# A change to a kernel

A Trainium2 kernel in raw Bass. Each change is traced through the code before it is run; then its result is given, and at the end why.

## The kernel

This version passes the check below. Parts that the changes do not touch are left out, as marked.

~~~python
from contextlib import ExitStack
import concourse.bass as bass
# ... lines 3 to 8 stand in the diff
def gnn_kernel(nc, a, out):
    N, D = a["x"].shape
    E = a["src"].shape[0]
    NW, WN = 20, 125
    GT, TE = 5, 128
    GE = GT * TE
    NG = E // GE
    RING = 5
    assert NW * WN == N and NG * GE == E and NG % RING == 0 and NG <= 128
    R = a["L2_gnn_weight"].shape[0]
    H, HD = a["L3_gnn_a_src"].shape
    DH = D + H
    D1 = a["L1_gnn_W1"].shape[1]
    KD, KH = D // 128, D1 // 128
    NC, CN = 5, N // 5
    EPS = 1e-5
    BIG = 1e30
# ... lines 26 to 28 left out
    with ExitStack() as ctx:
        def sb(name, shape, dt=F32):
            return ctx.enter_context(nc.sbuf_tensor(name, shape, dt))
        def sem(name):
# ... lines 33 to 38 stand in the diff
        acc = sb("acc", [WN, NW, DH])
        stats = sb("stats", [WN, NW, 6])
        mean_var = sb("mean_var", [WN, NW, 2])
        rstd = sb("rstd", [WN, NW])
        shift = sb("shift", [WN, NW])
        stage = sb("stage", [128, RING * GT * (DH + D)])
        rows = stage[:, 0:RING * GT * DH].rearrange("p (r j c) -> p r j c", r=RING, j=GT)
        attr = stage[:, RING * GT * DH:].rearrange("p (r j c) -> p r j c", r=RING, j=GT)
        src_idx = sb("src_idx", [128, NG + RING, GT], I32)
        rel_idx = sb("rel_idx", [128, NG + RING, GT], I32)
        dst_f = sb("dst_f", [128, NG, GT])
        slot = sb("slot", [128, RING, GT], I32)
        spans = sb("spans", [1, 2, NG], I32)
        src_f = sb("src_f", [128, NG, GT])
        onehot = sb("onehot", [128, GT, WN])
# ... lines 54 to 64 stand in the diff
        s_dst = sb("s_dst", [WN, NW, H])
        run_max = sb("run_max", [WN, NW, H])
# ... lines 67 to 73 stand in the diff
        xt_out = hT[0:WN, :, 0:R * D]
        hh_out = sb("hh_out", [WN, 2, DH])
        prod = sb("prod", [WN, 2, D])
# ... lines 77 to 90 left out
        mv1 = sb("mv1", [128, KH, 2])
        sc1 = sb("sc1", [128, 2, KH])
        st2 = sb("st2", [128, KD, NC, 6])
# ... lines 94 to 106 stand in the diff
        s_std = [sem(f"std_ready{l}") for l in range(5)]
        s_rstd = [sem(f"rstd_ready{l}") for l in range(5)]
        s_h = [sem(f"h_ready{l}") for l in range(4)]
        s_table = [sem(f"table_written{l}") for l in range(2)]
        s_x_new = {l: sem(f"x_new{l}") for l in (2, 3)}
        s_xt = [sem(f"xt_written{b}") for b in range(2)]
        s_hh = [sem(f"hh_written{b}") for b in range(2)]
        s_zero = [sem(f"acc_zero{l}") for l in range(4)]
        s_slot = [sem(f"slot_ready{l}") for l in range(4)]
        s_rows = [[sem(f"rows_gathered{l}_{b}") for b in range(RING)] for l in range(4)]
        s_attr = [sem(f"attr_loaded{b}") for b in range(RING)]
        s_onehot = [sem(f"onehot_ready{l}") for l in range(4)]
        s_sum = [sem(f"group_summed{l}") for l in range(4)]
        s_add, s_relu = sem("rows_added"), sem("rows_relu")
        s_nb, s_nt, s_ntc, s_mm, s_ev = ([sem(f"{n}{l}") for l in range(4)] for n in
                                         ("nodes_staged", "nodes_transposed", "nodesT_ready", "product_ready", "product_taken"))
        s_oht, s_ohtc, s_diag, s_spread, s_ref, s_back, s_arg, s_exp, s_msg, s_dec, s_dexp = (
            sem(n) for n in ("onehot_turned", "onehot_t_ready", "diag_ready", "scores_spread", "node_ref_ready",
                             "refs_at_edges", "exponent_ready", "exp_ready", "msg_ready", "decay_ready", "decay_exp"))
        s_z1p, s_z1, s_st1, s_sd1, s_bn, s_z1n = (sem(n) for n in ("z1_product", "z1_ready", "z1_stats", "z1_std", "bn_ready", "z1_normed"))
        s_z2p, s_z2, s_g = sem("z2_product"), sem("z2_ready"), sem("graph_sums_wanted")
# ... lines 128 to 133 stand in the diff
            return v.rearrange("(a d) -> a d", a=1).broadcast_to([n, v.shape[0]])
        def pairs(eng, step):
            for b in range(2):
                step(0, b, True)
            with eng.Fori(1, NW // 2) as i:
                for b in range(2):
                    step(i, b, False)
        def rings(eng, step):
# ... lines 142 to 154 stand in the diff
                self.eng, self.reg = eng, eng.alloc_register(f"visits_{nc.next_id()}")
                eng.reg_mov(self.reg, 0)
            def next(self):
                self.eng.reg_add(self.reg, self.reg, 1)
                return self.eng.snap(self.reg, min_val=1, max_val=self.most)
# ... lines 160 to 163 left out
        def _(sp):
            for i, n in enumerate(("dst", "src", "edge_type_8")):
                sp.dma_start(raw[:, i, :], a[n].rearrange("(g e) -> g e", e=GE)).then_inc(s_edges, 16)
# ... lines 167 to 178 left out
            loads += [(v2[:, i, :], a["L1_gnn_" + n].rearrange("(k p) -> p k", p=128))
                      for i, n in enumerate(("b2", "ln_w", "ln_b", "gn_w", "gn_b", "gn_ms"))]
            assert len(loads) == WEIGHT_LOADS
# ... lines 182 to 187 stand in the diff
            sp.dma_start(h_table[1].rearrange("(w p) d -> p w d", p=WN), h[:]).then_inc(s_table[1], 16)
            attr_h = a["edge_attr_256"].rearrange("(g j p) d -> g p j d", j=GT, p=TE)
            for b in range(RING):
                sp.dma_start(attr[:, b, :, :], attr_h[b, :, :, :]).then_inc(s_attr[b], 16)
            with sp.Fori(0, NG // RING - 1) as i:
                for b in range(RING):
                    sp.wait_ge(s_add, RING * i + b + 1)
# ... lines 195 to 197 left out
            sp.wait_ge(s_z2p, KD * NC)
# ... lines 199 to 202 left out
            def store_xt(i, b, first):
                sp.wait_ge(s_ev[2], R // 2 * (2 * i + b + 1))
# ... lines 205 to 208 left out
            def store_hh(i, b, first):
                sp.wait_ge(s_ev[3], 2 * i + b + 1)
# ... lines 211 to 216 stand in the diff
        @block.gpsimd
        def _(pool):
            nc.gpsimd.memset(ident[:], 0.0)
# ... lines 220 to 232 stand in the diff
                    pool.wait_ge(s, n)
                def step(i, b):
                    pool.wait_ge(s_slot[l], RING * i + b + 1)
                    pool.sem_inc(s_begun, 1)
                    for j in range(GT):
                        pool.indirect_dma_start(rows[:, b, j, 0:width], None, table,
                                                bass.IndirectOffsetOnAxis(ap=slot[:, b, j:j + 1], axis=0)
                                                ).then_inc(s_rows[l][b], 16)
                rings(pool, step)
            gathers(0, h_table[0], D, [(s_table[0], 16)])
# ... lines 243 to 248 stand in the diff
            pool.wait_ge(s_x_new[2], 1)
            nc.gpsimd.memset(acc[:], 0.0).then_inc(s_zero[3], 1)
            gathers(3, hh_table, DH, [(s_hh[b], 16 * NW // 2) for b in range(2)])
        @block.scalar
        def _(act):
# ... lines 254 to 260 left out
            def turned(l, blocks):
                def step(i, b, first):
                    act.wait_ge(s_nt[l], 2 * i + b + 1)
                    if not first:
                        act.wait_ge(s_mm[l], MM_STEPS[l] * (2 * i + b - 1))
                    nc.scalar.activation(nodesT_b[:, b, 0:blocks * WN], bank[b][:, 0:blocks * WN], ACT.Copy
                                         ).then_inc(s_ntc[l], 1)
# ... lines 268 to 302 left out
            def final_relu(i, b, first):
                if not first:
                    act.wait_ge(s_obt, 2 * i + b - 1)
                for k in range(KD):
                    last = nc.scalar.activation(nodesT_b[:, b, WN * k:WN * k + WN], hT[:, k, bass.ds(WN * (2 * i + b), WN)],
# ... lines 308 to 314 left out
            def attention(w):
                v = visits.next()
                act.wait_ge(s_oht, v)
                nc.scalar.activation(onehot_t[:, 0:4 * TE], bank[0][0:WN, :], ACT.Copy)
                nc.scalar.activation(onehot_t[:, 4 * TE:], bank[1][0:WN, 0:TE], ACT.Copy).then_inc(s_ohtc, 1)
                act.wait_ge(s_arg, v)
                nc.scalar.activation(msg[:, :, D:DH], score[:], ACT.Exp).then_inc(s_exp, 1)
                act.wait_ge(s_dec, v)
                nc.scalar.activation(decay[:], decay[:], ACT.Exp).then_inc(s_dexp, 1)
            visits = Visits(act)
# ... lines 325 to 328 left out
            nc.scalar.activation(acc[:, :, 0:D], acc[:, :, 0:D], ACT.Exp).then_inc(s_elud, 1)
        @block.tensor
# ... lines 331 to 346 stand in the diff
                    if not first:
                        pe.wait_ge(s_ntc[l], 2 * i + b - 1)
                    for k in range(blocks):
                        last = nc.tensor.transpose(bank[b][:, WN * k:WN * k + WN], nodes_b[:, b, 128 * k:128 * k + 128],
                                                   ident[0:WN, 0:WN])
                    last.then_inc(s_nt[l], 1)
                return step
            def two_steps(first_step, second_step):
# ... lines 355 to 358 left out
                with pe.Fori(1, NW // 2) as i:
                    for b in range(2):
# ... lines 361 to 367 stand in the diff
                    for j in range(GT):
                        last = nc.tensor.matmul(bank[6][0:WN, 0:width], onehot[:, j, :], data(j), start=(j == 0),
                                                stop=(j == GT - 1))
                    last.then_inc(s_sum[l], 1)
                def step(i, b):
# ... lines 373 to 383 stand in the diff
                if not first:
                    pe.wait_ge(s_ev[0], 2 * i + b - 1)
                for k in range(2 * KD):
                    last = nc.tensor.matmul(bank[2 + b][0:WN, 0:D], nodesT_b[:, b, WN * k:WN * k + WN], w0[:, k, :],
# ... lines 388 to 394 stand in the diff
                for m in range(KH):
                    if not first:
                        pe.wait_ge(s_z1, KH * (c - 1) + m + 1)
                    for k in range(KD):
                        last = nc.tensor.matmul(bank[2 + m][:, 0:CN], w1[:, k, 128 * m:128 * m + 128],
                                                hT[:, k, bass.ds(CN * c, CN)], start=(k == 0), stop=(k == KD - 1))
                    last.then_inc(s_z1p, 1)
# ... lines 402 to 405 left out
            def z2_chunk(c, first):
                for m in range(KD):
                    if not first:
                        pe.wait_ge(s_z2, KD * (c - 1) + m + 1)
                    for k in range(KH):
                        last = nc.tensor.matmul(bank[m][:, 0:CN], w2[:, k, 128 * m:128 * m + 128],
# ... lines 412 to 419 left out
            def out_back(i, b, first):
# ... lines 421 to 423 left out
                for k in range(KD):
                    last = nc.tensor.transpose(bank[2 + b][0:WN, 128 * k:128 * k + 128],
                                               nodesT_b[:, b, WN * k:WN * k + WN], ident[:])
                last.then_inc(s_obt, 1)
            pairs(pe, out_back)
            def products2(i, b, first):
                pe.wait_ge(s_ntc[2], 2 * i + b + 1)
                for q in range(R // 2):
                    if not (first and b == 0):
                        pe.wait_ge(s_ev[2], R // 2 * (2 * i + b - 1) + q + 1)
                    for k in range(KD):
                        last = nc.tensor.matmul(bank[2 + q][0:WN, :], nodesT_b[:, b, WN * k:WN * k + WN],
                                                w_rel[:, k, 2 * q:2 * q + 2, :].rearrange("p r d -> p (r d)"),
                                                start=(k == 0), stop=(k == KD - 1))
# ... lines 438 to 443 stand in the diff
                pe.wait_ge(s_ntc[3], 2 * i + b + 1)
                if not first:
                    pe.wait_ge(s_ev[3], 2 * i + b - 1)
                for k in range(KD):
                    last = nc.tensor.matmul(bank[2 + b][0:WN, 0:D], nodesT_b[:, b, WN * k:WN * k + WN], w_att[:, k, :],
                                            start=(k == 0), stop=(k == KD - 1))
# ... lines 450 to 467 stand in the diff
                                            node_ref[:], start=True, stop=True)
                last.then_inc(s_back, 1)
                pe.wait_ge(s_msg, v)
                for j in range(GT):
# ... lines 472 to 506 stand in the diff
                dve.drain()
                for w in range(NW):
# ... lines 509 to 514 left out
                V.scalar_tensor_tensor(shift[:], mean_var[:, :, 0], -1.0, rstd[:], ALU.mult, ALU.mult).then_inc(s_rstd[l], 1)
            def fill_slot(idx, g, b, l):
                V.tensor_copy(slot[:, b, :], idx[:, bass.ds(g, 1), :].rearrange("p g j -> p (g j)")).then_inc(s_slot[l], 1)
            def onehots(g, w, l, nodes=dst_f):
                for j in range(GT):
                    last = V.tensor_scalar(onehot[:, j, :], node_iota[:, bass.ds(w * WN, WN)],
                                           nodes[:, bass.ds(g, 1), j], None, ALU.is_equal)
                last.then_inc(s_onehot[l], 1)
            def sums(l, width, idx, before):
                for b in range(RING):
                    fill_slot(idx, b, b, l)
                visits = Visits(dve)
                dve.wait_ge(s_zero[l], 1)
                def step(i, b):
                    g = RING * i + b
                    before(i, b)
                    def visit(w):
                        v = visits.next()
                        onehots(g, w, l, src_f if l == 2 else dst_f)
                        dve.wait_ge(s_sum[l], v)
                        V.tensor_tensor(acc[:, bass.ds(w, 1), 0:width].rearrange("p w d -> p (w d)"),
                                        acc[:, bass.ds(w, 1), 0:width].rearrange("p w d -> p (w d)"),
                                        bank[6][0:WN, 0:width], ALU.add)
                        dve.drain()
                    each_window(dve, g, visit, by=int(l == 2))
                    fill_slot(idx, g + RING, b, l)
                rings(dve, step)
            dve.wait_ge(s_x, 16)
# ... lines 543 to 550 stand in the diff
            dve.drain()
            def stage0(i, b, first):
                if not first:
# ... lines 554 to 577 left out
            staged_and_taken(stage0, take0)
            norm(1)
            def add_attr(i, b):
# ... lines 581 to 587 stand in the diff
                w = 2 * i + b
                V.tensor_tensor(nodes_b[:, b, 0:D], acc[:, bass.ds(w, 1), 0:D].rearrange("p w d -> p (w d)"),
                                window(h, w), ALU.add).then_inc(s_nb[1], 1)
# ... lines 591 to 671 left out
            def stage_h(l):
                def step(i, b, first):
                    dve.wait_ge(s_h[l], 2 * i + b + 1)
                    if not first:
                        dve.wait_ge(s_nt[l], 2 * i + b - 1)
                    V.tensor_copy(nodes_b[:, b, 0:D], window(h, 2 * i + b)).then_inc(s_nb[l], 1)
                return step
            def take2(i, b, first):
                if not first:
                    dve.wait_ge(s_xt[b], 16 * i)
# ... lines 682 to 688 stand in the diff
                            ALU.add)
            dve.drain()
            V.scalar_tensor_tensor(x[:], acc[:, :, 0:D], 0.0, x[:], ALU.max, ALU.add).then_inc(s_x_new[2], 1)
# ... lines 692 to 695 left out
            def take3(i, b, first):
# ... lines 697 to 706 left out
                V.tensor_reduce(hh_out[:, b, D:DH], prod[:, 0, :].rearrange("p (h d) -> p h d", h=H), AX.X, ALU.add
                                ).then_inc(s_ev[3], 1)
                dve.drain()
            staged_and_taken(stage_h(3), take3)
# ... lines 711 to 726 stand in the diff
                        V.tensor_tensor(diag, ident[:].rearrange("p (h e) -> p h e", h=1).broadcast_to([128, H, TE]), s_src,
                                        ALU.mult).then_inc(s_diag, 1)
                        dve.drain()
                        dve.wait_ge(s_spread, tiles.next())
# ... lines 731 to 734 left out
                        dve.drain()
                        V.tensor_reduce(tile_max[:, j, :], masked, AX.X, ALU.max)
# ... lines 737 to 742 stand in the diff
                    V.scalar_tensor_tensor(node_ref[:, H:2 * H], node_ref[:, H:2 * H], SLOPE, node_ref[:, H:2 * H],
                                           ALU.mult, ALU.max).then_inc(s_ref, 1)
# ... lines 745 to 767 left out
                    for of, to, dec in ((mine, mine, 0), (bank[6][0:WN, 0:DH], fresh[:], 1)):
                        e = decay[:, dec, :]
                        V.tensor_tensor(heads(to[:, 0:D]), heads(of[:, 0:D]),
                                        e.rearrange("p (h d) -> p h d", d=1).broadcast_to([WN, H, HD]), ALU.mult)
                        V.tensor_tensor(to[:, D:DH], of[:, D:DH], e, ALU.mult)
# ... lines 773 to 779 stand in the diff
            V.tensor_scalar_max(s_dst[:], acc[:, :, D:DH], 1e-30)
            dve.drain()
# ... lines 782 to 827 left out
~~~

## The check

Each version is built for the chip and then run in the instruction-level simulator with its race detector on. The run must end, and the outputs must be finite and agree with the reference within bounds. A version can fail by a data race, a semaphore race, a deadlock, NaN or inf, wrong values, a read of memory that it has not written, or a refusal by the build. The simulator fills memory that was never written with NaN and refuses most reads of bytes that still belong to an earlier tile.

## Change 1, to the kernel above

~~~diff
--- before.py
+++ after.py
@@ -3,6 +3,7 @@
 from concourse import mybir
 F32 = mybir.dt.float32
 I32 = mybir.dt.int32
+F16 = mybir.dt.float16
 ALU = mybir.AluOpType
 ACT = mybir.ActivationFunctionType
 AX = mybir.AxisListType
@@ -33,6 +34,7 @@
             return ctx.enter_context(nc.semaphore(name))
         h_table = [nc.dram_tensor(f"h_table{l}", (N, D), F32, kind="Internal").ap() for l in range(2)]
         xt_table = nc.dram_tensor("xt_table", (R * N, D), F32, kind="Internal").ap()
+        start_table = nc.dram_tensor("start_table", (NG, GE), F32, kind="Internal").ap()
         hh_table = nc.dram_tensor("hh_table", (N, DH), F32, kind="Internal").ap()
         x = sb("x", [WN, NW, D])
         h = sb("h", [WN, NW, D])
@@ -54,11 +56,19 @@
         node_iota = sb("node_iota", [128, N])
         ident = sb("ident", [128, 128])
         ones = sb("ones", [128, 128])
-        onehot_t = sb("onehot_t", [WN, GE])
-        penalty = sb("penalty", [WN, GE])
-        diag = attr[:, 1, :, :].rearrange("p j c -> p (j c)")[:, 0:H * TE].rearrange("p (h e) -> p h e", h=H)
-        masked = attr[0:WN, 2, :, :].rearrange("p j c -> p (j c)")[:, 0:H * TE].rearrange("p (h e) -> p h e", h=H)
-        msg = sb("msg", [128, GT, DH])
+        hT = sb("hT", [128, KD, N])
+        scratch = hT[:].rearrange("p k n -> p (k n)")
+        onehot_t = scratch[0:WN, 0:GE]
+        penalty = scratch[0:WN, GE:2 * GE]
+        msg = scratch[:, 2 * GE:2 * GE + GT * DH].rearrange("p (j c) -> p j c", j=GT)
+        run = scratch[0:H, 2 * GE + GT * DH:3 * GE + GT * DH]
+        tail = stage[:, RING * GT * DH:]
+        diag = tail[:, 0:H * TE].rearrange("p (h e) -> p h e", h=H)
+        masked = tail[0:WN, H * TE:2 * H * TE].rearrange("p (h e) -> p h e", h=H)
+        starts = tail[0:H, 2 * H * TE:2 * H * TE + RING * GE].rearrange("p (r e) -> p r e", r=RING)
+        last_f = sb("last_f", [128, NG, GT])
+        last_max = sb("last_max", [128, GT, H + 1])
+        seen = sb("seen", [WN, 1])
         tile_max = sb("tile_max", [WN, GT, H])
         node_ref = sb("node_ref", [WN, 2 * H])
         score = sb("score", [128, GT, H])
@@ -67,7 +77,6 @@
         new_max = sb("new_max", [WN, H])
         decay = sb("decay", [WN, 2, H])
         fresh = sb("fresh", [WN, DH])
-        hT = sb("hT", [128, KD, N])
         z1T = stage[:, 0:KH * N].rearrange("p (k n) -> p k n", k=KH)
         nodes_b = sb("nodes_b", [WN, 2, 2 * D])
         nodesT_b = sb("nodesT_b", [128, 2, 4 * WN])
@@ -94,13 +103,30 @@
         mv2 = sb("mv2", [128, KD, 2])
         t2 = sb("t2", [128, 8, KD])
         g1 = sb("g1", [128, 4])
-        bank = [ctx.enter_context(nc.psum_tensor(f"bank{i}", [128, 512], F32)) for i in range(8)]
+        psum = ctx.enter_context(nc.psum_tensor("psum", [128, 8 * 512], F32))
+        bank = [psum[:, 512 * i:512 * i + 512] for i in range(8)]
         raw = stage[0:NG, 0:3 * GE].bitcast(I32).rearrange("p (a e) -> p a e", a=3)
-        flt = stage[0:NG, 3 * GE:6 * GE].rearrange("p (a e) -> p a e", a=3)
+        flt = stage[0:NG, 3 * GE:7 * GE].rearrange("p (a e) -> p a e", a=4)
+        starts_g = stage[0:NG, 7 * GE:8 * GE]
         span_f = sb("span_f", [NG, 6])
-        bounds = sb("bounds", [NG, NW - 1])
-        cmp = sb("cmp", [NG, 4, NW - 1])
-        rank = sb("rank", [NG, 6])
+        bounds = sb("bounds", [128, NW + RING + 1])
+        cmp = sb("cmp", [NG, 2, NW - 1])
+        rank = sb("rank", [NG, 7])
+        src_g, rel_g, pos_g, win_g, above, inside, order = (scratch[0:NG, GE * k:GE * k + GE] for k in range(7))
+        spare = stage[0:NG, 0:GE]
+        iotas = scratch[:, 7 * GE:7 * GE + (NG * GT + 1 + TE) // 2].bitcast(F16)
+        tile_iota, lane_iota = iotas[:, 0:NG * GT], iotas[:, NG * GT + 1:NG * GT + 1 + TE]
+        zeros = sb("zeros", [128, 320])
+        place_of_group = sb("place_of_group", [NG, 2])
+        before = sb("before", [128, 128])
+        reach = sb("reach", [NG, NW + 1])
+        share = sb("share", [NG, NW])
+        total = sb("total", [128, NW])
+        offset = sb("offset", [128, NW])
+        base = sb("base", [NG, NW + RING])
+        moves = sb("moves", [128, 4, NG, GT])
+        turn_t = scratch[:, 0:GT * 320].bitcast(F16).rearrange("p (j t) -> p j t", j=GT)
+        turn_p = scratch[:, GT * 320:GT * 320 + GT * TE].bitcast(F16).rearrange("p (j k e) -> p j k e", j=GT, k=2)
         s_edges, s_x, s_w, s_const = sem("edges_loaded"), sem("x_loaded"), sem("weights_loaded"), sem("constants_ready")
         s_flt, s_lists_t, s_lists = sem("lists_float"), sem("lists_transposed"), sem("lists_ready")
         s_var = [sem(f"var_ready{l}") for l in range(5)]
@@ -128,6 +154,11 @@
         s_gp, s_sd, s_fin, s_ob, s_obt = sem("graph_sums"), sem("std_wanted"), sem("affine_ready"), sem("out_staged"), sem("out_transposed")
         s_sdr = sem("std_done")
         s_wrel = sem("w_rel_loaded")
+        s_pen, s_pent, s_starts = sem("starts_ready"), sem("start_table_written"), [sem(f"starts_loaded{b}") for b in range(RING)]
+        s_share, s_prefix, s_digits, s_digits_t, s_moves = (sem(n) for n in ("shares_ready", "shares_summed", "digits_ready", "digits_turned", "moves_ready"))
+        s_turn, s_turned, s_perm, s_posi = sem("turns_ready"), sem("edges_turned"), sem("permuted_out"), sem("positions_ready")
+        s_sT, s_run, s_runT, s_lastv, s_nmax = (sem(n) for n in ("scores_turned", "runs_ready", "runs_back", "last_max_ready", "node_max_ready"))
+        s_scanned = sem("scans_seen")
         s_begun = sem("gathers_begun")
         s_elu, s_elud, s_out = sem("elu_arg"), sem("elu_done"), sem("out_written")
         def row_bc(v, n):
@@ -142,13 +173,14 @@
             with eng.Fori(0, NG // RING) as i:
                 for b in range(RING):
                     step(i, b)
-        def each_window(eng, g, step, by=0):
-            word = eng.value_load(spans[0:1, by, bass.ds(g, 1)], min_val=0, max_val=32 * NW + NW - 1)
+        def each_window(eng, g, step, by=0, flag=False):
+            word = eng.value_load(spans[0:1, by, bass.ds(g, 1)], min_val=0, max_val=1024 + 32 * NW + NW - 1)
             why = "the list holds windows of nodes"
             first = nc.s_assert_within(eng.snap(word & 31), 0, NW - 1, skip_runtime_bounds_check_because=why)
-            end = nc.s_assert_within(eng.snap(word >> 5), 1, NW, skip_runtime_bounds_check_because=why)
+            end = nc.s_assert_within(eng.snap((word >> 5) & 31), 1, NW, skip_runtime_bounds_check_because=why)
+            mixed = eng.snap(word >> 10) if flag else None
             with eng.Fori(first, end) as w:
-                step(w)
+                step(w, mixed) if flag else step(w)
         class Visits:
             def __init__(self, eng, steps=1):
                 self.most = steps * NG * NW
@@ -182,6 +214,8 @@
             with nc.allow_non_contiguous_dma("vectors of a few hundred elements"):
                 for dst, src in loads:
                     sp.dma_start(dst, src).then_inc(s_w, 16)
+            sp.wait_ge(s_pen, 1)
+            sp.dma_start(start_table, starts_g).then_inc(s_pent, 16)
             sp.wait_ge(s_h[0], NW)
             sp.dma_start(h_table[0].rearrange("(w p) d -> p w d", p=WN), h[:]).then_inc(s_table[0], 16)
             sp.wait_ge(s_h[1], NW)
@@ -211,6 +245,15 @@
                 sp.dma_start(hh_h[bass.ds(2 * i + b, 1), :, :].rearrange("w p d -> (w p) d"),
                              hh_out[:, b, :]).then_inc(s_hh[b], 16)
             pairs(sp, store_hh)
+            def load_starts(g, b):
+                sp.dma_start(starts[:, b, :], start_table[bass.ds(g, 1), :].broadcast_to([H, GE])).then_inc(s_starts[b], 16)
+            sp.wait_ge(s_x_new[2], 1)
+            for b in range(RING):
+                load_starts(b, b)
+            with sp.Fori(0, NG // RING - 1) as i:
+                for b in range(RING):
+                    sp.wait_ge(s_slot[3], RING * i + b + 1 + RING)
+                    load_starts(RING * i + b + RING, b)
             sp.wait_ge(s_x_new[3], 1)
             sp.dma_start(out.rearrange("(w p) d -> p w d", p=WN), x[:]).then_inc(s_out, 16)
             sp.wait_ge(s_out, 16)
@@ -220,13 +263,22 @@
             nc.gpsimd.memset(ones[:], 1.0)
             nc.gpsimd.memset(src_idx[:, NG:, :], 0)
             nc.gpsimd.memset(rel_idx[:, NG:, :], 0)
-            nc.gpsimd.iota(bounds[:], [[WN, NW - 1]], base=WN, channel_multiplier=0, allow_small_or_imprecise_dtypes=True)
+            nc.gpsimd.memset(zeros[:], 0.0)
+            nc.gpsimd.iota(place_of_group[:], [[GE - 1, 2]], base=0, channel_multiplier=GE, allow_small_or_imprecise_dtypes=True)
+            nc.gpsimd.memset(before[:], 1.0)
+            nc.gpsimd.memset(base[:], 0.0)
+            nc.gpsimd.iota(tile_iota, [[1, NG * GT]], base=0, channel_multiplier=0, allow_small_or_imprecise_dtypes=True)
+            nc.gpsimd.iota(lane_iota, [[1, TE]], base=0, channel_multiplier=0, allow_small_or_imprecise_dtypes=True)
+            nc.gpsimd.iota(bounds[:], [[WN, NW + RING + 1]], base=0, channel_multiplier=0, allow_small_or_imprecise_dtypes=True)
             nc.gpsimd.iota(node_iota[:], [[1, N]], base=0, channel_multiplier=0, allow_small_or_imprecise_dtypes=True)
             pool.drain()
+            nc.gpsimd.affine_select(out=before[:], in_=before[:], compare_op=ALU.is_gt, fill=0.0, base=0,
+                                    pattern=[[1, 128]], channel_multiplier=-1)
             nc.gpsimd.affine_select(out=ident[:], in_=ident[:], compare_op=ALU.not_equal, fill=1.0, base=0,
                                     pattern=[[-1, 128]], channel_multiplier=1).then_inc(s_const, 1)
             nc.gpsimd.memset(acc[:], 0.0).then_inc(s_zero[0], 1)
             pool.wait_ge(s_lists, 1)
+            pool.wait_ge(s_pent, 16)
             nc.gpsimd.memset(rows[:, :, :, D:D + 1], 1.0).then_inc(s_zero[0], 1)
             def gathers(l, table, width, written):
                 for s, n in written:
@@ -243,6 +295,9 @@
             pool.wait_ge(s_nb[0], NW)
             nc.gpsimd.memset(acc[:], 0.0).then_inc(s_zero[1], 1)
             gathers(1, h_table[1], D, [(s_table[1], 16)])
+            pool.wait_ge(s_perm, 1)
+            nc.gpsimd.iota(moves[:, 2, :, :].rearrange("p g j -> p (g j)"), [[TE, NG * GT]], base=0, channel_multiplier=1,
+                           allow_small_or_imprecise_dtypes=True).then_inc(s_posi, 1)
             pool.wait_ge(s_nb[1], NW)
             nc.gpsimd.memset(acc[:], 0.0).then_inc(s_zero[2], 1)
             gathers(2, xt_table, D, [(s_xt[b], 16 * NW // 2) for b in range(2)])
@@ -331,16 +386,17 @@
         def _(pe):
             pe.wait_ge(s_const, 1)
             pe.wait_ge(s_flt, 1)
-            for i in range(3):
+            for i, part in enumerate((flt[:, 0, :], flt[:, 1, :], flt[:, 3, :])):
                 for j in range(GT):
                     q = i * GT + j
                     last = nc.tensor.transpose(bank[q // 4][:, 128 * (q % 4):128 * (q % 4) + NG],
-                                               flt[:, i, TE * j:TE * j + TE], ident[0:NG, 0:NG])
+                                               part[:, TE * j:TE * j + TE], ident[0:NG, 0:NG])
             last.then_inc(s_lists_t, 1)
             pe.wait_ge(s_flt, 2)
-            for k in range(2):
-                last = nc.tensor.transpose(bank[4][0:1, NG * k:NG * k + NG], span_f[:, 4 + k:5 + k], ident[0:NG, 0:NG])
-            last.then_inc(s_lists_t, 1)
+            nc.tensor.transpose(bank[4][0:1, 0:NG], span_f[:, 2:3], ident[0:NG, 0:NG]).then_inc(s_lists_t, 1)
+            pe.wait_ge(s_share, 1)
+            nc.tensor.matmul(bank[5][0:NG, 0:NW], before[0:NG, 0:NG], share[:], start=True, stop=True)
+            nc.tensor.matmul(bank[5][:, NW:2 * NW], ones[0:NG, :], share[:], start=True, stop=True).then_inc(s_prefix, 1)
             def turn(l, blocks):
                 def step(i, b, first):
                     pe.wait_ge(s_nb[l], 2 * i + b + 1)
@@ -361,7 +417,7 @@
                         first_step(i, b, False)
                     for b in range(2):
                         second_step(i, b, False)
-            def sums(l, width, data, ready):
+            def sums(l, width, data, ready, after=lambda i, b: None):
                 visits = Visits(pe)
                 def visit(w):
                     pe.wait_ge(s_onehot[l], visits.next())
@@ -373,11 +429,20 @@
                     ready(i, b)
                     data_b[0] = b
                     each_window(pe, RING * i + b, visit, by=int(l == 2))
+                    after(i, b)
                 rings(pe, step)
             data_b = [0]
             pe.wait_ge(s_zero[0], 2)
             sums(0, D + 1, lambda j: rows[:, data_b[0], j, 0:D + 1],
                  lambda i, b: pe.wait_ge(s_rows[0][b], 16 * GT * (i + 1)))
+            pe.wait_ge(s_digits, 1)
+            for i, part in enumerate((order, inside, above, rel_g)):
+                for j in range(GT):
+                    q = i * GT + j
+                    last = nc.tensor.transpose(bank[q // 4][:, 128 * (q % 4):128 * (q % 4) + NG],
+                                               part[:, TE * j:TE * j + TE], ident[0:NG, 0:NG])
+            last.then_inc(s_digits_t, 1)
+            pe.wait_ge(s_moves, 1)
             pe.wait_ge(s_w, 16 * WEIGHT_LOADS)
             def products0(i, b, first):
                 pe.wait_ge(s_ntc[0], 2 * i + b + 1)
@@ -388,7 +453,25 @@
                                             start=(k == 0), stop=(k == 2 * KD - 1))
                 last.then_inc(s_mm[0], 1)
             two_steps(turn(0, 2 * KD), products0)
-            sums(1, D, lambda j: rows[:, data_b[0], j, 0:D], lambda i, b: pe.wait_ge(s_relu, RING * i + b + 1))
+            HALF = (NG * GT + 1) // 2
+            def permute(j_stat, j_mov, start, stop):
+                for k in range(2):
+                    for part in range(2):
+                        n = min(HALF, NG * GT - HALF * part)
+                        last = nc.tensor.matmul(bank[2 * k + part][:, 0:n], j_stat(k), j_mov(HALF * part, n), start=start, stop=stop)
+                return last
+            pe.wait_ge(s_ntc[0], NW)
+            pe.wait_ge(s_ev[0], NW)
+            permute(lambda k: ident[:], lambda o, n: zeros[:, 0:n], True, False).then_inc(s_turned, 1)
+            def permute_group(i, b):
+                pe.wait_ge(s_turn, RING * i + b + 1)
+                for j in range(GT):
+                    last = permute(lambda k: turn_p[:, j, k, :], lambda o, n: turn_t[:, j, o:o + n], False, False)
+                last.then_inc(s_turned, 1)
+            sums(1, D, lambda j: rows[:, data_b[0], j, 0:D], lambda i, b: pe.wait_ge(s_relu, RING * i + b + 1),
+                 permute_group)
+            permute(lambda k: ident[:], lambda o, n: zeros[:, 0:n], False, True).then_inc(s_turned, 1)
+            pe.wait_ge(s_perm, 1)
             pairs(pe, turn(1, KD))
             pe.wait_ge(s_ntc[1], NW)
             def z1_chunk(c, first):
@@ -438,6 +521,9 @@
                     last.then_inc(s_mm[2], 1)
             pe.wait_ge(s_wrel, 16 * KD)
             two_steps(turn(2, KD), products2)
+            pe.wait_ge(s_flt, 3)
+            nc.tensor.transpose(bank[6][0:1, 0:NG], span_f[:, 2:3], ident[0:NG, 0:NG]).then_inc(s_lists_t, 1)
+            pe.wait_ge(s_lists, 2)
             sums(2, D, lambda j: rows[:, data_b[0], j, 0:D],
                  lambda i, b: pe.wait_ge(s_rows[2][b], 16 * GT * (i + 1)))
             def products3(i, b, first):
@@ -450,18 +536,38 @@
                 last.then_inc(s_mm[3], 1)
             two_steps(turn(3, KD), products3)
             visits, tiles = Visits(pe), Visits(pe, GT)
-            def attention(w):
-                v = visits.next()
-                pe.wait_ge(s_onehot[3], v)
-                for j in range(GT):
-                    last = nc.tensor.transpose(bank[j // 4][0:WN, TE * (j % 4):TE * (j % 4) + TE], onehot[:, j, :], ident[:])
-                last.then_inc(s_oht, 1)
+            fast = Visits(pe)
+            def highest_by_scan():
+                u = fast.next()
+                for j in range(GT):
+                    last = nc.tensor.transpose(psum[0:H, 1024 + TE * j:1024 + TE * j + TE], rows[:, data_b[0], j, D:DH], ident[:])
+                last.then_inc(s_sT, 1)
+                pe.wait_ge(s_run, u)
+                pe.sem_inc(s_scanned, 1)
+                for j in range(GT):
+                    last = nc.tensor.transpose(bank[5][:, H * j:H * j + H], run[:, TE * j:TE * j + TE], ident[0:H, 0:H])
+                last.then_inc(s_runT, 1)
+                pe.wait_ge(s_lastv, u)
+                for j in range(GT):
+                    last = nc.tensor.matmul(bank[7][0:WN, 0:H + 1], onehot[:, j, :], last_max[:, j, :], start=(j == 0), stop=(j == GT - 1))
+                last.then_inc(s_nmax, 1)
+            def highest_by_mask():
                 for j in range(GT):
                     pe.wait_ge(s_diag, tiles.next())
                     for q in range(2):
                         last = nc.tensor.matmul(bank[2 + q][0:WN, :], onehot[:, j, :],
                                                 diag[:, 4 * q:4 * q + 4, :].rearrange("p h e -> p (h e)"), start=True, stop=True)
                     last.then_inc(s_spread, 1)
+            def attention(w, mixed):
+                v = visits.next()
+                pe.wait_ge(s_onehot[3], v)
+                for j in range(GT):
+                    last = nc.tensor.transpose(bank[j // 4][0:WN, TE * (j % 4):TE * (j % 4) + TE], onehot[:, j, :], ident[:])
+                last.then_inc(s_oht, 1)
+                with pe.If(mixed > 0):
+                    highest_by_mask()
+                with pe.Else():
+                    highest_by_scan()
                 pe.wait_ge(s_ref, v)
                 for j in range(GT):
                     last = nc.tensor.matmul(bank[4][:, 2 * H * j:2 * H * j + 2 * H], onehot_t[:, TE * j:TE * j + TE],
@@ -472,35 +578,50 @@
                     last = nc.tensor.matmul(bank[6][0:WN, 0:DH], onehot[:, j, :], msg[:, j, :], start=(j == 0),
                                             stop=(j == GT - 1))
                 last.then_inc(s_sum[3], 1)
-            rings(pe, lambda i, b: each_window(pe, RING * i + b, attention))
+            def step3(i, b):
+                pe.wait_ge(s_rows[3][b], 16 * GT * (i + 1))
+                data_b[0] = b
+                each_window(pe, RING * i + b, attention, flag=True)
+            rings(pe, step3)
         @block.vector
         def _(dve):
             V = nc.vector
             dve.wait_ge(s_edges, 48)
-            V.tensor_copy(flt[:], raw[:])
-            dve.drain()
-            V.scalar_tensor_tensor(flt[:, 2, :], flt[:, 2, :], float(N), flt[:, 0, :], ALU.mult, ALU.add).then_inc(s_flt, 1)
-            for k in range(2):
-                V.tensor_reduce(span_f[:, k:k + 1], flt[:, k, :], AX.X, ALU.min)
-                V.tensor_reduce(span_f[:, 2 + k:3 + k], flt[:, k, :], AX.X, ALU.max)
+            V.tensor_copy(flt[:, 0:3, :], raw[:])
+            dve.drain()
+            V.tensor_tensor(flt[:, 3, 0:GE - 1], flt[:, 0, 0:GE - 1], flt[:, 0, 1:GE], ALU.not_equal)
+            V.memset(flt[:, 3, GE - 1:GE], 1.0).then_inc(s_flt, 1)
+            V.scalar_tensor_tensor(rel_g, flt[:, 2, :], float(N), flt[:, 0, :], ALU.mult, ALU.add)
+            V.tensor_copy(src_g, flt[:, 1, :])
+            dve.drain()
+            V.tensor_tensor(flt[:, 2, 0:GE - 1], flt[:, 0, 0:GE - 1], flt[:, 0, 1:GE], ALU.is_gt)
+            V.tensor_reduce(span_f[:, 0:1], flt[:, 0, :], AX.X, ALU.min)
+            V.tensor_reduce(span_f[:, 1:2], flt[:, 0, :], AX.X, ALU.max)
+            dve.drain()
+            V.memset(starts_g[:, 0:1], -BIG)
+            V.tensor_scalar(starts_g[:, 1:GE], flt[:, 3, 0:GE - 1], -BIG, None, ALU.mult).then_inc(s_pen, 1)
+            V.tensor_reduce(rank[:, 6:7], flt[:, 2, 0:GE - 1], AX.X, ALU.max)
             dve.wait_ge(s_const, 1)
             dve.drain()
-            for q in range(4):
-                V.tensor_scalar(cmp[:, q, :], bounds[:], span_f[:, q:q + 1], None, ALU.is_le)
-            dve.drain()
-            V.tensor_reduce(rank[:, 0:4], cmp[:], AX.X, ALU.add)
-            dve.drain()
-            V.tensor_scalar(rank[:, 4:6], rank[:, 2:4], 1.0, 32.0, ALU.add, ALU.mult)
-            dve.drain()
-            V.tensor_tensor(span_f[:, 4:6], rank[:, 4:6], rank[:, 0:2], ALU.add).then_inc(s_flt, 1)
+            def span(windows):
+                for q in range(2):
+                    V.tensor_scalar(cmp[:, q, :], windows, span_f[:, q:q + 1], None, ALU.is_le)
+                dve.drain()
+                V.tensor_reduce(rank[:, 0:2], cmp[:], AX.X, ALU.add)
+                dve.drain()
+                V.tensor_scalar(rank[:, 2:3], rank[:, 1:2], 1.0, 32.0, ALU.add, ALU.mult)
+                dve.drain()
+                V.tensor_tensor(span_f[:, 2:3], rank[:, 2:3], rank[:, 0:1], ALU.add)
+                dve.drain()
+            span(bounds[0:NG, 1:NW])
+            V.scalar_tensor_tensor(span_f[:, 2:3], rank[:, 6:7], 1024.0, span_f[:, 2:3], ALU.mult, ALU.add).then_inc(s_flt, 1)
             dve.wait_ge(s_lists_t, 1)
-            for i, ts in enumerate(((dst_f,), (src_idx, src_f), (rel_idx,))):
+            for i, t in enumerate((dst_f, src_idx, last_f)):
                 for j in range(GT):
                     q = i * GT + j
-                    for t in ts:
-                        V.tensor_copy(t[:, 0:NG, j], bank[q // 4][:, 128 * (q % 4):128 * (q % 4) + NG])
+                    V.tensor_copy(t[:, 0:NG, j], bank[q // 4][:, 128 * (q % 4):128 * (q % 4) + NG])
             dve.wait_ge(s_lists_t, 2)
-            V.tensor_copy(spans[:], bank[4][0:1, 0:2 * NG].rearrange("p (k g) -> p k g", k=2)).then_inc(s_lists, 1)
+            V.tensor_copy(spans[0:1, 0, :], bank[4][0:1, 0:NG]).then_inc(s_lists, 1)
             def statistics(w, of):
                 V.bn_stats(stats[:, bass.ds(w, 1), :].rearrange("p w s -> p (w s)"), of)
             def norm(l):
@@ -543,8 +664,69 @@
             with dve.Fori(0, NW) as w:
                 statistics(w, window(x, w))
             norm(0)
-            sums(0, D + 1, src_idx, lambda i, b: None)
-            dve.drain()
+            V.memset(reach[:, 0:1], float(GE))
+            V.memset(reach[:, NW:NW + 1], 0.0)
+            with dve.Fori(1, NW) as w:
+                V.tensor_scalar(above, src_g, bounds[0:NG, bass.ds(w, 1)], None, ALU.is_ge)
+                dve.drain()
+                V.tensor_reduce(reach[:, bass.ds(w, 1)], above, AX.X, ALU.add)
+                dve.drain()
+            V.memset(pos_g, 0.0)
+            V.memset(win_g, 0.0)
+            dve.drain()
+            V.tensor_tensor(share[:], reach[:, 0:NW], reach[:, 1:NW + 1], ALU.subtract).then_inc(s_share, 1)
+            dve.wait_ge(s_prefix, 1)
+            V.tensor_copy(total[:], bank[5][:, NW:2 * NW])
+            dve.drain()
+            V.tensor_tensor_scan(offset[:], total[:], zeros[:, 0:NW], 0.0, ALU.add, ALU.add)
+            dve.drain()
+            V.tensor_tensor(offset[:], offset[:], total[:], ALU.subtract)
+            dve.drain()
+            V.scalar_tensor_tensor(base[:, 0:NW], bank[5][0:NG, 0:NW], -1.0, offset[0:NG, :], ALU.add, ALU.add)
+            dve.drain()
+            def rank_edges(i, b):
+                if b:
+                    return
+                w = bass.ds(i, 1)
+                V.tensor_scalar(above, src_g, bounds[0:NG, bass.ds(i + 1, 1)], None, ALU.is_ge)
+                dve.drain()
+                V.scalar_tensor_tensor(inside, src_g, bounds[0:NG, w], above, ALU.is_ge, ALU.subtract)
+                V.tensor_tensor(win_g, win_g, above, ALU.add)
+                dve.drain()
+                V.tensor_tensor_scan(order, inside, zeros[0:NG, 0:1].broadcast_to([NG, GE]), base[:, w], ALU.add, ALU.add)
+                dve.drain()
+                V.tensor_tensor(order, order, inside, ALU.mult)
+                dve.drain()
+                V.tensor_tensor(pos_g, pos_g, order, ALU.add)
+                dve.drain()
+            sums(0, D + 1, src_idx, rank_edges)
+            dve.drain()
+            ints = lambda t: t.bitcast(I32)
+            V.tensor_copy(ints(above), pos_g)
+            V.tensor_copy(ints(spare), rel_g)
+            V.scalar_tensor_tensor(src_g, win_g, -float(WN), src_g, ALU.mult, ALU.add)
+            dve.drain()
+            V.tensor_single_scalar(ints(inside), ints(above), 7, ALU.arith_shift_right)
+            dve.drain()
+            V.tensor_single_scalar(ints(above), ints(above), TE - 1, ALU.bitwise_and)
+            V.tensor_single_scalar(ints(win_g), ints(spare), 11, ALU.arith_shift_right)
+            V.tensor_single_scalar(ints(rel_g), ints(spare), 2047, ALU.bitwise_and)
+            dve.drain()
+            V.tensor_copy(order, ints(above))
+            V.tensor_copy(pos_g, ints(inside))
+            dve.drain()
+            V.tensor_copy(above, ints(rel_g))
+            V.tensor_copy(inside, ints(win_g))
+            dve.drain()
+            V.scalar_tensor_tensor(rel_g, src_g, 16.0, inside, ALU.mult, ALU.add)
+            dve.drain()
+            V.tensor_copy(inside, pos_g).then_inc(s_digits, 1)
+            dve.wait_ge(s_digits_t, 1)
+            for i in range(4):
+                for j in range(GT):
+                    q = i * GT + j
+                    last = V.tensor_copy(moves[:, i, :, j], bank[q // 4][:, 128 * (q % 4):128 * (q % 4) + NG])
+            last.then_inc(s_moves, 1)
             V.tensor_scalar_max(rstd[:], acc[:, :, D], 1.0)
             dve.drain()
             V.reciprocal(rstd[:], rstd[:])
@@ -581,7 +763,22 @@
                 dve.wait_ge(s_rows[1][b], 16 * GT * (i + 1))
                 dve.wait_ge(s_attr[b], 16 * (i + 1))
                 V.tensor_tensor(rows[:, b, :, 0:D], rows[:, b, :, 0:D], attr[:, b, :, :], ALU.add).then_inc(s_add, 1)
+                g = RING * i + b
+                dve.wait_ge(s_turned, g + 1)
+                for j in range(GT):
+                    lane, tile, low, high = (moves[:, k, bass.ds(g, 1), j] for k in range(4))
+                    V.tensor_scalar(turn_t[:, j, 0:NG * GT], tile_iota, tile, None, ALU.is_equal)
+                    V.tensor_scalar(turn_p[:, j, 0, :], lane_iota, lane, low, ALU.is_equal, ALU.mult)
+                    last = V.tensor_scalar(turn_p[:, j, 1, :], lane_iota, lane, high, ALU.is_equal, ALU.mult)
+                last.then_inc(s_turn, 1)
             sums(1, D, src_idx, add_attr)
+            dve.wait_ge(s_turned, NG + 2)
+            HALF = (NG * GT + 1) // 2
+            flat = lambda t: t.rearrange("p g j -> p (g j)")
+            for k in range(2):
+                V.tensor_copy(flat(moves[:, k, :, :])[:, 0:HALF], bank[2 * k][:, 0:HALF])
+                last = V.tensor_copy(flat(moves[:, k, :, :])[:, HALF:], bank[2 * k + 1][:, 0:NG * GT - HALF])
+            last.then_inc(s_perm, 1)
             def stage1(i, b, first):
                 if not first:
                     dve.wait_ge(s_nt[1], 2 * i + b - 1)
@@ -682,7 +879,30 @@
                 for q in range(R // 2):
                     dve.wait_ge(s_mm[2], R // 2 * (2 * i + b) + q + 1)
                     V.tensor_copy(xt_out[:, b, 2 * D * q:2 * D * q + 2 * D], bank[2 + q][0:WN, :]).then_inc(s_ev[2], 1)
+            low, high, place, spare2 = (flat(moves[:, k, :, :]) for k in range(4))
+            V.tensor_copy(ints(spare2), high)
+            dve.drain()
+            V.tensor_single_scalar(ints(high), ints(spare2), 15, ALU.bitwise_and)
+            V.tensor_single_scalar(ints(spare2), ints(spare2), 4, ALU.arith_shift_right)
+            dve.drain()
+            V.scalar_tensor_tensor(flat(rel_idx[:, 0:NG, :]), ints(high), 2048.0, low, ALU.mult, ALU.add)
+            V.tensor_copy(flat(src_f[:]), ints(spare2))
+            dve.wait_ge(s_posi, 1)
+            dve.drain()
+            for w in range(1, NW):
+                V.tensor_scalar(low, place, offset[:, w:w + 1], float(WN), ALU.is_ge, ALU.mult)
+                dve.drain()
+                V.tensor_tensor(flat(src_f[:]), flat(src_f[:]), low, ALU.add)
+                dve.drain()
+            for q in range(2):
+                V.tensor_copy(span_f[:, q:q + 1], place_of_group[:, q:q + 1])
+            dve.drain()
+            span(offset[0:NG, 1:NW])
+            V.tensor_copy(span_f[:, 0:1], span_f[:, 0:1]).then_inc(s_flt, 1)
             staged_and_taken(stage_h(2), take2)
+            dve.wait_ge(s_lists_t, 3)
+            V.tensor_copy(spans[0:1, 1, :], bank[6][0:1, 0:NG]).then_inc(s_lists, 1)
+            dve.wait_ge(s_lists, 2)
             sums(2, D, rel_idx, lambda i, b: None)
             dve.drain()
             V.tensor_tensor(acc[:, :, 0:D], acc[:, :, 0:D], bias_rel[:].rearrange("p (a d) -> p a d", a=1).broadcast_to([WN, NW, D]),
@@ -711,16 +931,29 @@
             V.memset(run_max[:], -BIG)
             for b in range(RING):
                 fill_slot(src_idx, b, b, 3)
-            visits, tiles = Visits(dve), Visits(dve, GT)
+            visits, tiles, fast = Visits(dve), Visits(dve, GT), Visits(dve)
             dve.wait_ge(s_zero[3], 1)
             heads = lambda t: t.rearrange("p (h d) -> p h d", h=H)
             def attention(i, b):
                 g = RING * i + b
                 dve.wait_ge(s_rows[3][b], 16 * GT * (i + 1))
-                def visit(w):
-                    v = visits.next()
-                    onehots(g, w, 3)
-                    dve.wait_ge(s_ohtc, v)
+                def highest_by_scan():
+                    u = fast.next()
+                    dve.wait_ge(s_starts[b], 16 * (i + 1))
+                    dve.wait_ge(s_sT, u)
+                    V.tensor_tensor_scan(run, starts[:, b, :], psum[0:H, 1024:1024 + GE], -BIG, ALU.add, ALU.max
+                                         ).then_inc(s_run, 1)
+                    dve.wait_ge(s_runT, u)
+                    is_last = last_f[:, bass.ds(g, 1), :].rearrange("p g (j h) -> p (g j) h", h=1)
+                    V.tensor_tensor(last_max[:, :, 0:H], bank[5][:, 0:GT * H].rearrange("p (j h) -> p j h", j=GT),
+                                    is_last.broadcast_to([128, GT, H]), ALU.mult)
+                    V.tensor_copy(last_max[:, :, H:H + 1], is_last).then_inc(s_lastv, 1)
+                    dve.wait_ge(s_nmax, u)
+                    V.tensor_scalar(seen[:], bank[7][0:WN, H:H + 1], BIG, -BIG, ALU.mult, ALU.add)
+                    dve.drain()
+                    V.tensor_scalar(node_ref[:, H:2 * H], bank[7][0:WN, 0:H], seen[:], None, ALU.add)
+                    dve.drain()
+                def highest_by_mask():
                     V.tensor_scalar(penalty[:], onehot_t[:], BIG, -BIG, ALU.mult, ALU.add)
                     for j in range(GT):
                         s_src = rows[:, b, j, D:DH].rearrange("p (h e) -> p h e", e=1).broadcast_to([128, H, TE])
@@ -737,6 +970,14 @@
                     dve.drain()
                     V.tensor_reduce(node_ref[:, H:2 * H], tile_max[:].rearrange("p j h -> p h j"), AX.X, ALU.max)
                     dve.drain()
+                def visit(w, mixed):
+                    v = visits.next()
+                    onehots(g, w, 3)
+                    dve.wait_ge(s_ohtc, v)
+                    with dve.If(mixed > 0):
+                        highest_by_mask()
+                    with dve.Else():
+                        highest_by_scan()
                     V.tensor_tensor(node_ref[:, H:2 * H], node_ref[:, H:2 * H], window(s_dst, w), ALU.add)
                     V.tensor_copy(node_ref[:, 0:H], window(s_dst, w))
                     dve.drain()
@@ -773,7 +1014,7 @@
                     dve.drain()
                     V.tensor_tensor(mine, mine, fresh[:], ALU.add)
                     dve.drain()
-                each_window(dve, g, visit)
+                each_window(dve, g, visit, flag=True)
                 fill_slot(src_idx, g + RING, b, 3)
             rings(dve, attention)
             dve.drain()
~~~

### Trace

**Step 1. The hunks in order.**
- F16 is added; `start_table` (DRAM) is added.
- `hT` moves up, and `onehot_t`, `penalty`, `msg`, `run` become views of it. `diag`, `masked`, `starts` become views of the back of `stage`. `last_f`, `last_max`, `seen` are new.
- PSUM becomes one tensor with `bank[i]` as slices. `flt` grows to four rows; `starts_g`, the sort scratch, `iotas`, `moves`, `turn_t`, `turn_p` are added.
- About 22 semaphores are added, and `each_window` gets a flag in bit 10.
- SP stores `start_table` and loads `starts` in a ring of five.
- Pool adds constants, a wait on `s_pent`, and an iota into `moves[:, 2]`.
- PE adds prefix matmuls, digit transposes, a permutation in banks 0 to 3 during layer 1, a late span transpose, and two branches in layer 3.
- DVE adds the sort by source, unpacking, and a segmented max by scan.

**Step 2. Sizes and views of hT.** GE = 640. `H` is split `4 * q` over two halves, so H = 8; `edge_attr_256` gives D = 256, DH = 264, KD = 2. `hT` holds 5000 floats. `turn_t` has 640 fp16 columns per j, so NG*GT must be at most 640; NG <= 128 and a multiple of 5 gives at most 125, 625 columns.
- Sort rows 0..6 end at 4480. `iotas` take (625+1+128)//2 = 377, ending at 4857. `lane_iota` begins at element 626, inside.
- `turn_t` ends at 1600, `turn_p` at 2240. Both overlie `src_g`..`win_g` but not `iotas`.
- In layer 3, `msg` spans 1280..2600 and `run` 2600..3240. Everything is in bounds.

**Step 3. Start of the kernel.** Are `flt` and `starts_g` overwritten too early? They lie at 1920..5120 of `stage`, inside `rows`. Pool writes `rows` only after `pool.wait_ge(s_lists, 1)` and `pool.wait_ge(s_pent, 16)`. The first follows `s_lists_t`, so PE has read `flt`; the second means the DMA has read `starts_g`. PE reads parts 0, 1, 3 after `s_flt` 1, while DVE rewrites only part 2, after a drain. No overlap remains.

**Step 4. Counting windows.** `reach` columns 1..19 come from the loop, 0 and 20 from memsets. `before` is one where m > k, so `before[0:NG, 0:NG]` sums earlier groups. PE sends this after `s_share`; DVE reads bank 5 after `s_prefix`. The second `start=True` in bank 5 clears bits and not data, as the Trainium skill's PSUM page says, and nothing accumulates onto these two results afterwards. `offset` is inclusive minus `total`, hence exclusive.

`rank_edges` runs for b = 0, i = 0..24. At i = 24 it reads `bounds` column 25 of 26 and `base` column 24 of 25, which Pool zeroed. At i = 20 and above nobody is inside. The scan starts at prefix+offset-1 and adds one per member, so the first member gets its own slot.

**Step 5. Digits.** Are bit views read as floats? `above` holds pos as integers, `inside` takes pos>>7, then `above` takes pos&127. After a drain `order` and `pos_g` get the floats; after another, `above` gets rel&2047 and `inside` rel>>11. `rel_g` becomes local source*16 + high, at most 124*16+9 = 1993, and `inside` becomes the tile. All values are within 2047, exact in fp16, as are tiles up to 624. `spare` overlies `rows` slot 0, but layer 0's last sum was awaited, and Pool's next gathers wait for `s_nb[0]`, which DVE raises later.

Transposes fill banks 0..4 after `s_digits`; DVE copies after `s_digits_t`, and PE waits `s_moves` before writing those banks again. Ordered both ways.

**Step 6. Permutation.** Can PE and DVE block each other? The zero pass raises `s_turned` to 1. Group 0: DVE waits 1, writes, raises `s_turn` to 1, then does its windows; PE does the same windows, waits `s_turn` 1, multiplies, and `s_turned` is 2. Group 1 waits 2. Group 124 waits 125; PE reaches 126, the closing pass 127 = `NG + 2`. No cycle.

Banks 0..3 were released by `s_ntc[0]` and `s_ev[0]` at NW, and layer 1 sums in bank 6. Only the first pass has start set, and each bank holds one group of 313 or 312 columns, so nobody clears the bits midway. PE waits `s_perm` before `turn(1, KD)`, so neither the banks nor `hT` are reused early.

**Step 7. Unpacking.** Pool writes `moves[:, 2]` after `s_perm`; by then the turn instructions that read it have been consumed by PE. DVE waits `s_posi` before reading `place`. `high` is split by 15 and >>4, and `rel_idx` = high*2048 + low. `src_f` gains 125 for each offset not above the position. `low` is reused only after the drain. Positions 640g and 640g+639 give the span. `s_flt` 3, `s_lists_t` 3, `s_lists` 2 occur in that order on both engines, and PE waits `s_lists` 2 before loading the word. DVE raises `s_flt` 3 before it begins the staged loop that PE finishes first.

**Step 8. The starts ring.** `starts` takes 2048..5248 of a 6400-float tail, clear of `diag` and `masked`. Loads begin after `s_x_new[2]`, past layer 1's use of `attr` and `z1T`. Does SP read `start_table` before its write landed, as it never waits `s_pent`? Pool waits it, then raises `s_zero[0]`, PE waits that at 2, and every later DVE result, `s_x_new[2]` included, follows. The reload for g+5 waits `s_slot[3]` at g+6, raised after step g; i stops at 23, so the last load is group 124. Each slot is awaited as `16 * (i + 1)` in the scan path.

**Step 9. Scan path.** `flt[2]` marks a falling destination, so a sorted group takes the scan. State is (start + state) max score; at a boundary -1e30 makes the score win, and two add to -2e30, finite. The sT transposes occupy columns 1024..1663, each within bank 2 or 3, and the Trainium skill's advanced page permits an engine to read several banks.

Visit u: PE sT, DVE scan raises `s_run`, PE turns to bank 5, DVE reads and raises `s_lastv`, PE sums to bank 7, DVE reads. Visit u+1 writes banks 2/3 only behind `s_run`, bank 5 behind the next `s_run`, bank 7 behind the next `s_lastv`. `last_max` is rewritten after `s_nmax`. PE reads `rows` behind the added `s_rows[3]` wait; the slot is refilled only after DVE's windows. Each node has one run, so the product is its maximum, and `seen` gives 0 or -1e30. Both engines branch on the same word.

**Step 10. Operands and space.** Each new two-input operation has at most one PSUM input. The pointer scalars in `turn_p` are both fp32. fp16 pairs with fp16 in each matmul, fp32 with fp32. Views removed from SBUF give back 10,400 bytes; `moves` (10,000), `last_f`, `zeros` and the small ones add about 14,800, a net growth near 4.4 KB. The full total cannot be formed, as lines 77 to 90 are left out.

**Step 11. Weighing.** No step ended in a fault. The riskiest access is the `turn_t`/`turn_p` overlay on `hT` with accumulation held open in banks 0 to 3 over layer 1, closed by `dve.wait_ge(s_turned, g + 1)` and `pe.wait_ge(s_perm, 1)`. Residual doubt lies in space and in the branches inside loops. The forecast is a pass.

Verdict before the run: it passes the check (chance of passing: 75 in 100).

### Result

The version passed the check.

## Why change 1 passed

A near version failed with a data race:

~~~text
RaceCondition: Single-core race (core 0)
WRITE(stage) without proper synchronization with prior op READ(stage) which is DVE instruction #4, but this WRITE is only synchronized with DVE instructions through #1.
Prior Instruction I-3005 : DVE TensorScalarPtr out=[dt.float32@hT_set+640:[[5000, 125], [1, 640]]] in=[dt.float32@stage_set+3200:[[13000, 125], [1, 640]], 2500, dt.float32@stage_set+1920:[[13000, 125], [1, 640]]] op0=AluOpType.mult reverse0=False op1=AluOpType.add reverse1=False apply_transpose=False is_tensor_scalar_addr=False is_scalar_tensor_tensor=True is_tensor_tensor_scan=False negate_second_output=False 
[cut]
~~~

From that version to this one (the hunks that bear on the fault; 7 others are left out):

~~~diff
--- before.py
+++ after.py
@@ -590,4 +594,5 @@
             V.scalar_tensor_tensor(rel_g, flt[:, 2, :], float(N), flt[:, 0, :], ALU.mult, ALU.add)
             V.tensor_copy(src_g, flt[:, 1, :])
+            dve.drain()
             V.tensor_tensor(flt[:, 2, 0:GE - 1], flt[:, 0, 0:GE - 1], flt[:, 0, 1:GE], ALU.is_gt)
             V.tensor_reduce(span_f[:, 0:1], flt[:, 0, :], AX.X, ALU.min)
~~~

The version holds because each early reuse of `flt` comes after its readers are known to have finished. The tightest spot is row 2. `V.scalar_tensor_tensor(rel_g, flt[:, 2, :], float(N), flt[:, 0, :], ALU.mult, ALU.add)` reads it, and shortly afterwards `V.tensor_tensor(flt[:, 2, 0:GE - 1], flt[:, 0, 0:GE - 1], flt[:, 0, 1:GE], ALU.is_gt)` overwrites it on the same engine.

The near version had no `dve.drain()` between `V.tensor_copy(src_g, flt[:, 1, :])` and that write. Its message names the reader: I-3005, with scale 2500 and input `stage_set+3200`. Row 2 of `flt` starts at 3 * 640 + 2 * 640 = 3200. The write is printed only as `WRITE(stage)`; it is likely the `is_gt` line. The message states the rule: the write was synchronized only through DVE instruction #1, while the read is #4, so issue order alone does not count. The added drain supplies the order.

On the chip the skill page is milder: a stale read-after-write is removed by one intervening operation. It measures no write-after-read, and no run here was on a chip. PE is not endangered by the overwrite, as it transposes rows 0, 1 and 3 of `flt`.

The trace in hindsight. The forecast was right. Step 3 touched the deciding line with "DVE rewrites only part 2, after a drain", but used it against PE; it did not name the read of `flt[:, 2, :]` by the `rel_g` instruction that the drain protects. Recounted: `turn_p` ends at 2240, `s_turned` reaches 127 with NG 125, the last `starts` load is group 124, and net growth is near 4.4 KB. The result settles the doubt over space and the build of branches inside loops. The skip of `s_starts` in a mixed group stays untested as far as the print shows, since the inputs are not printed. Step 10 could not form the full space total because lines are left out.

To carry over. When a change reuses a scratch row in place on the Vector engine, check that a drain or wait stands between the last instruction reading the row and the one overwriting it, even with both on one queue.
